# A change to a kernel

A Trainium2 kernel in raw Bass. Each change is traced through the code before it is run; then its result is given, and at the end why.

## The inputs

From the reference program:

~~~python
kernel_name = 'mk_macaron_d4_jaxref_r8_d0d5e8'
~~~

The reference program's inputs, by name, type and shape:

~~~text
L0_attn_src: float32 [16, 256, 128]
L0_attn_Wq: float32 [128, 128]
L0_attn_bq: float32 [128]
L0_attn_Wk: float32 [128, 128]
L0_attn_bk: float32 [128]
L0_attn_Wv: float32 [128, 128]
L0_attn_bv: float32 [128]
L0_attn_Wo: float32 [128, 128]
L0_attn_bo: float32 [128]
L0_ffn_wg: float32 [64, 128]
L0_ffn_shared_w1: float32 [768, 128]
L0_ffn_shared_w2: float32 [128, 384]
L0_ffn_expert_w1: float32 [64, 768, 128]
L0_ffn_expert_w2: float32 [64, 128, 384]
L1_attn_in_W: float32 [128, 128]
L1_attn_in_b: float32 [128]
L1_attn_log_dt: float32 [128]
L1_attn_C: float32 [128, 32, 2]
L1_attn_log_A_real: float32 [128, 32]
L1_attn_A_imag: float32 [128, 32]
L1_attn_D_skip: float32 [128]
L1_attn_glu_W: float32 [256, 128]
L1_attn_glu_b: float32 [256]
L1_attn_out_W: float32 [128, 128]
L1_attn_out_b: float32 [128]
L1_ffn_U1: float32 [128, 32]
L1_ffn_V1: float32 [32, 512]
L1_ffn_b1: float32 [512]
L1_ffn_U2: float32 [512, 32]
L1_ffn_V2: float32 [32, 128]
L1_ffn_b2: float32 [128]
L2_attn_Wq: float32 [128, 128]
L2_attn_Wk: float32 [128, 128]
L2_attn_Wv: float32 [128, 128]
L2_attn_Wo: float32 [128, 128]
L2_attn_global_token_indices: int32 [16]
L2_ffn_W1: float32 [512, 128]
L2_ffn_b1: float32 [512]
L2_ffn_W2: float32 [128, 512]
L2_ffn_b2: float32 [128]
L3_attn_ln_w: float32 [128]
L3_attn_ln_b: float32 [128]
L3_attn_in_proj_w: float32 [512, 128]
L3_attn_conv_w: float32 [256, 1, 4]
L3_attn_conv_b: float32 [256]
L3_attn_x_proj_w: float32 [40, 256]
L3_attn_dt_proj_w: float32 [256, 8]
L3_attn_dt_proj_b: float32 [256]
L3_attn_A_log: float32 [256, 16]
L3_attn_D: float32 [256]
L3_attn_out_proj_w: float32 [128, 256]
L3_ffn_qw: float32 [128, 128]
L3_ffn_qb: float32 [128]
L3_ffn_kw: float32 [128, 32]
L3_ffn_kb: float32 [32]
L3_ffn_vw: float32 [128, 32]
L3_ffn_vb: float32 [32]
L3_ffn_ow: float32 [128, 128]
L3_ffn_ob: float32 [128]
L3_ffn_gate_w: float32 [128, 8]
L3_ffn_w1: float32 [8, 128, 256]
L3_ffn_w2: float32 [8, 256, 128]
L3_ffn_norm1_w: float32 [128]
L3_ffn_norm2_w: float32 [128]
~~~

## The kernel

This version passes the check below. Parts that the changes do not touch are left out, as marked.

~~~python
from contextlib import ExitStack
import concourse.bass as bass
from concourse import mybir
F32 = mybir.dt.float32
BF16 = mybir.dt.bfloat16
U32 = mybir.dt.uint32
I32 = mybir.dt.int32
ALU = mybir.AluOpType
ACT = mybir.ActivationFunctionType
AX_X = mybir.AxisListType.X
P = 128
D = 128
# ... lines 13 to 39 left out
    def bank(self, name, dt=F32):
# ... lines 41 to 214 left out
class Front:
    def __init__(self, ph, c, x, perm=None, norm=True, late=False):
        nc = ph.nc
        self.nc, self.c, self.x, self.norm, self.late = nc, c, x, norm, late
# ... lines 219 to 221 left out
        self.bank = ph.bank("front")
# ... lines 223 to 233 left out
    def dve_rows(self, v, k, p):
# ... lines 235 to 241 left out
        if k == 0 and not self.late:
# ... lines 243 to 246 left out
    def pool_start(self, g):
        if self.norm:
            self.norms.pool(g, 0)
            if not self.late:
# ... lines 251 to 406 left out
        def real(k):
            return 0 <= k < GROUPS
# ... lines 409 to 530 left out
def ternary_ffn(nc, c, name, w):
    with Phase(nc, name) as ph:
# ... lines 533 to 556 left out
                nc.gpsimd.tensor_tensor(tiles4(c.x, k), tiles4(c.x, k), b2[:, :].unsqueeze(1).to_broadcast([P, TPG, D]),
                                        ALU.add).then_inc(biased, 1)
            fr.pool_start(g)
            g.wait_ge(weights, 32)
            nc.gpsimd.tensor_scalar(b2[:, :], b2[:, :], 0.5, None, ALU.mult).then_inc(half, 1)
            g.wait_ge(half, 1)
            for k in range(GROUPS):
                add_bias(k)
            nx.pool(g)
        @block.vector
        def _(v):
            fr.dve_start(v)
            def add(k):
                v.wait_ge(biased, k + 1)
                add_output(nc, c, v, ob, o_done, o_free, k)
            for k in range(-3, GROUPS):
                if 0 <= k + 3 < GROUPS:
                    fr.dve_rows(v, k + 3, (k + 3) % 2)
                if tern and k == -2:
                    for _ in tern.dve(v, ob):
                        pass
                if k >= 0:
                    add(k)
                    follow(v, nx, o_free, k)
        @block.scalar
        def _(a):
            def gelu(k, p, fs):
                for f in fs:
                    a.wait_ge(h_done, 4 * k + f + 1)
                    nc.scalar.activation(hT[p][:, f, :], hb[f][:, :], ACT.Gelu,
                                         bias=b1[:, f:f + 1]).then_inc(gelu_done, 1)
            def group(at):
                if at(1):
                    gelu(at(1)[2], at(1)[1], (0, 1))
                if at(2):
                    fr.act(a, at(2)[2], at(2)[1])
                if at(1):
                    gelu(at(1)[2], at(1)[1], (2, 3))
            fr.act(a, 0, 0)
            fr.act(a, 1, 1)
            a.wait_ge(weights, 32)
            gelu(0, 0, range(4))
            stream(a, GROUPS, 2, group)
        @block.tensor
        def _(pe):
            def hidden(k, p, fs):
                pe.wait_ge(fr.xnT_ready, k + 1)
                for f in fs:
                    if not first(k):
                        pe.wait_ge(gelu_done, 4 * k - 3 + f)
                    nc.tensor.matmul(hb[f][:, :], w1[:, f * P:(f + 1) * P], fr.xnT[p][:, :], start=True,
                                     stop=True).then_inc(h_done, 1)
            def output(k, p, ts):
                if 0 in ts:
                    pe.wait_ge(gelu_done, 4 * k + 4)
                    if not first(k):
                        pe.wait_ge(o_free, k)
                for t in ts:
                    o = ob[:, t * D:(t + 1) * D]
                    for f in range(4):
                        m = nc.tensor.matmul(o, hT[p][:, f, t * P:(t + 1) * P], w2[:, f, :], start=(f == 0),
                                             stop=(f == 3))
                if TPG - 1 in ts:
                    m.then_inc(o_done, 1)
            def group(at):
                i, u, k = at(0)
                if at(1):
                    hidden(at(1)[2], at(1)[1], (0, 1))
                output(k, u, (0, 1))
                if at(2):
                    fr.pe(pe, at(2)[2], at(2)[1])
                if at(1):
                    hidden(at(1)[2], at(1)[1], (2, 3))
                output(k, u, (2, 3))
            fr.pe(pe, 0, 0)
            fr.pe(pe, 1, 1)
            if tern:
                tern.pe(pe, c.ones, ob)
                pe.wait_ge(tern.steps, tern.MADE)
            hidden(0, 0, range(4))
# ... lines 637 to 643 stand in the diff
        self.nc, self.c, self.m, self.source, self.bank = ph.nc, c, m, source, bank
        self.wg = ph.sb("wg", [P, E])
        self.row = [ph.sb(f"row{i}", [P, TPG, m.R]) for i in range(self.DEPTH)]
        self.idx = [ph.sb(f"idx{i}", [P, TPG * K], U32) for i in range(self.DEPTH)]
        self.xT = [ph.sb(f"xT{i}", [P, GT]) for i in range(2)]
        self.read = [ph.sb(f"read{i}", [P, 2, TPG, E]) for i in range(2)]
        self.first_slot = ph.sb("first_slot", [P, E])
        self.gates, self.slot, self.over = (ph.sb(n, [P, TPG, E]) for n in ("gates", "slot", "over"))
        self.top, self.topi, self.topf = ph.sb("top", [P, TPG, 8]), ph.sb("topi", [P, TPG, 8], U32), ph.sb("topf", [P, TPG * K])
        self.slotf, self.total = ph.sb("slotf", [P, TPG * K]), ph.sb("total", [P, TPG])
        self.hot, self.pick = [ph.sb(f"hot{i}", [P, TPG * K, E]) for i in range(2)], ph.sb("pick", [P, TPG * K, E])
        self.mask = ph.sb("mask", [P, TPG, E], BF16)
        self.before = [ph.sb(f"before{i}", [P, TPG, E], BF16) for i in range(2)]
        (self.gate_in, self.consts, self.scaled, self.row_ready, self.fronted, self.xT_ready, self.made, self.copied,
         self.e_ready, self.steps, self.masked, self.before_ready, self.weighed, self.idx_ready, self.rows_free) = (
            ph.sem(n) for n in ("gate_in", "rconsts", "src_ready", "row_ready", "fronted", "xT_ready", "lr_made", "lr_copied",
                                "re_ready", "rsteps", "masked", "before_ready", "weighed", "idx_ready", "rows_free"))
        self.sent = [ph.sem(f"sent{i}") for i in range(2)]
        self.count = 0
        self.paced_until = TILES // 2
    def group(self, b, first):
# ... lines 665 to 672 stand in the diff
        sp.dma_start(self.wg[:, :], w["L3_ffn_gate_w"]).then_inc(self.gate_in, 16)
    def pool_start(self, g):
        g.sem_inc(self.rows_free, self.DEPTH)
        self.last_slot = g.to_reg(SLOTS - 1)
    def pool_row(self, g, n):
        g.wait_ge(self.scaled, TPG * (n + 1))
        if n >= self.DEPTH:
            g.wait_ge(self.sent[n % 2], self.PER * ((n - self.DEPTH) // 2 + 1))
        self.nc.gpsimd.tensor_copy(self.row[n % self.DEPTH][:, :, 0:D], tiles4(self.source, n)).then_inc(self.row_ready, 1)
    def pool_begin(self, g, n):
        g.wait_ge(self.row_ready, n + 1)
        g.wait_ge(self.idx_ready, n + 1)
        if n == 0:
            g.wait_ge(self.m.rows_cleared, self.m.ROWS_CLEARED)
    def pool_tile(self, g, n, t):
        u = n % self.DEPTH
        for j in range(self.K):
            g.indirect_dma_start(out=self.m.rows, out_offset=bass.IndirectOffsetOnAxis(
                ap=self.idx[u][:, self.K * t + j:self.K * t + j + 1], axis=0), in_=self.row[u][:, t, :], in_offset=None,
                bounds_check=self.last_slot, oob_is_err=False).then_inc(self.sent[n % 2], 16)
    def pool_end(self, g, n):
        if n:
            g.wait_ge(self.sent[1 - n % 2], self.PER * ((n + 1) // 2))
            g.sem_inc(self.rows_free, 1)
    def tiles(self, b):
        new, old = self.ranked(b), self.ranked(b - 1)
        half = TPG // 2
        if b >= self.paced_until:
            return [(new, t) for t in range(TPG)] if new is not None else []
        return ([(old, t) for t in range(half, TPG)] if old is not None else []) + (
            [(new, t) for t in range(half)] if new is not None else [])
    def pool(self, g, b, step_done):
        if self.group(b, 4) is not None:
            self.pool_row(g, self.group(b, 4))
        tiles = self.tiles(b)
        for k, (n, t) in enumerate(tiles):
            if t == 0:
                self.pool_begin(g, n)
            if b < self.paced_until:
                g.wait_ge(step_done, 16 * b + (7 + 5 * k if len(tiles) == 2 else 4 + 3 * k))
            self.pool_tile(g, n, t)
            if t == TPG - 1:
                self.pool_end(g, n)
    def step(self, v, ins):
        self.count += 1
        ins.then_inc(self.steps, 1)
        v.wait_ge(self.steps, self.count)
    def dve_start(self, v):
        self.nc.vector.tensor_scalar(self.first_slot[:, :], self.c.expert_id[:, 0:self.E], float(self.CAP), None, ALU.mult
                                     ).then_inc(self.consts, 1)
        self.nc.vector.memset(self.before[0][:, 0, :], 0.0).then_inc(self.consts, 1)
    def spread(self, a):
        return a.unsqueeze(2).to_broadcast([P, TPG, self.E])
    def dve_copy(self, v, b):
        lg, rk = self.group(b, 5), self.ranked(b)
        if lg is None and rk is None:
            return
        k = self.passes(b)
        lo, hi = 0 if lg is not None else 1, 2 if rk is not None else 1
        n = TPG * self.E
        v.wait_ge(self.made, k + 1)
        self.nc.vector.tensor_copy(self.read[k % 2][:, lo:hi, :, :].rearrange("p x t e -> p (x t e)"),
                                   self.bank[:, lo * n:hi * n]).then_inc(self.copied, 1)
    def dve_slots(self, v, b, n):
        V, k, E, K = self.nc.vector, self.passes(b), self.E, self.K
        v.wait_ge(self.copied, k + 1)
        if n == 0:
            v.wait_ge(self.consts, 2)
        r3 = self.read[k % 2][:, 1, :, :]
        V.tensor_scalar(self.over[:, :, :], r3, float(self.CAP), FAR, ALU.is_ge, ALU.mult)
        self.step(v, V.tensor_tensor(self.slot[:, :, :], r3, self.first_slot[:, :].unsqueeze(1).to_broadcast([P, TPG, E]),
                                     ALU.add))
        self.step(v, V.tensor_tensor(self.slot[:, :, :], self.slot[:, :, :], self.over[:, :, :], ALU.add))
        self.step(v, V.tensor_tensor(self.pick[:, :, :].rearrange("p (t j) e -> p t j e", t=TPG),
                                     self.hot[n % 2][:, :, :].rearrange("p (t j) e -> p t j e", t=TPG),
                                     self.slot[:, :, :].unsqueeze(2).to_broadcast([P, TPG, K, E]), ALU.mult))
        self.step(v, V.tensor_reduce(self.slotf[:, :], self.pick[:, :, :], AX_X, ALU.add))
        V.tensor_copy(self.idx[n % self.DEPTH][:, :], self.slotf[:, :]).then_inc(self.idx_ready, 1)
    def dve_gates(self, v, n):
        V = self.nc.vector
        v.wait_ge(self.e_ready, n + 1)
        self.step(v, V.tensor_scalar(self.gates[:, :, :], self.gates[:, :, :], 1.0, None, ALU.add))
        self.step(v, V.reciprocal(self.gates[:, :, :], self.gates[:, :, :]))
        for t in range(TPG):
            ins = V.max(self.top[:, t, :], self.gates[:, t, :])
        self.step(v, ins)
        for t in range(TPG):
            ins = V.max_index(self.topi[:, t, :], self.top[:, t, :], self.gates[:, t, :])
        self.step(v, ins)
    def dve_choose(self, v, n):
        V, u, E, K = self.nc.vector, n % 2, self.E, self.K
        hot = self.hot[u]
        self.step(v, V.tensor_copy(self.topf[:, :].rearrange("p (t j) -> p t j", t=TPG), self.topi[:, :, 0:K]))
        self.step(v, V.tensor_tensor(hot[:, :, :], self.c.expert_id[:, 0:E].unsqueeze(1).to_broadcast([P, TPG * K, E]),
                                     self.topf[:, :].unsqueeze(2).to_broadcast([P, TPG * K, E]), ALU.is_equal))
        h4 = hot[:, :, :].rearrange("p (t j) e -> p t j e", t=TPG)
        with self.nc.allow_low_precision("zeros and ones, counts up to 32"):
            V.tensor_tensor(self.mask[:, :, :], h4[:, :, 0, :], h4[:, :, 1, :], ALU.add).then_inc(self.masked, 1)
            v.wait_ge(self.masked, n + 1)
            if n == 0:
                v.wait_ge(self.consts, 2)
            for t in range(TPG):
                nxt = self.before[u][:, t + 1, :] if t + 1 < TPG else self.before[1 - u][:, 0, :]
                ins = V.tensor_tensor(nxt, self.before[u][:, t, :], self.mask[:, t, :], ALU.add)
                if t + 1 < TPG:
                    self.step(v, ins)
            ins.then_inc(self.before_ready, 1)
    def dve_weights(self, v, n):
        V, u, E = self.nc.vector, n % self.DEPTH, self.E
        self.step(v, V.tensor_reduce(self.total[:, :], self.top[:, :, 0:self.K], AX_X, ALU.add))
        self.step(v, V.tensor_scalar(self.total[:, :], self.total[:, :], 1e-6, None, ALU.add))
        self.step(v, V.reciprocal(self.total[:, :], self.total[:, :]))
        v.wait_ge(self.rows_free, n + 1)
        V.tensor_tensor(self.row[u][:, :, D:D + E], self.gates[:, :, :], self.spread(self.total[:, :]), ALU.mult
                        ).then_inc(self.weighed, 1)
        second = self.hot[n % 2][:, :, :].rearrange("p (t j) e -> p t j e", t=TPG)[:, :, 1, :]
# ... lines 789 to 794 stand in the diff
            if u == 3:
# ... lines 796 to 803 stand in the diff
            a.wait_ge(self.fronted, n + 1)
            self.nc.scalar.activation(self.xT[n % 2][:, :], self.bank[:, :], ACT.Copy).then_inc(self.xT_ready, 1)
    def act_exp(self, a, b):
        n = self.group(b, 5)
        if n is not None:
            k = self.passes(b)
            a.wait_ge(self.copied, k + 1)
            if n:
                a.wait_ge(self.weighed, n)
            self.nc.scalar.activation(self.gates[:, :, :], self.read[k % 2][:, 0, :, :], ACT.Exp, scale=-1.0
                                      ).then_inc(self.e_ready, 1)
    def pe_front(self, pe, n):
        pe.wait_ge(self.scaled, TPG * (n + 1))
        for t in range(TPG):
            ins = self.nc.tensor.transpose(self.bank[:, t * P:(t + 1) * P], self.source[:, TPG * n + t, :], self.c.ident[:, :])
        ins.then_inc(self.fronted, 1)
    def pe_choose(self, pe, lg, rk):
        w = TPG * self.E
        if lg is not None:
            if lg == 0:
                pe.wait_ge(self.gate_in, 16)
            pe.wait_ge(self.xT_ready, lg + 1)
            for t in range(TPG):
                ins = self.nc.tensor.matmul(self.bank[:, t * self.E:(t + 1) * self.E], self.xT[lg % 2][:, t * P:(t + 1) * P],
                                            self.wg[:, :], start=True, stop=True)
        if rk is not None:
            pe.wait_ge(self.before_ready, rk + 1)
            self.nc.tensor.matmul(self.bank[:, w:2 * w], self.c.ones_b[:, :],
                                  self.before[rk % 2][:, :, :].rearrange("p t e -> p (t e)"), start=True, stop=False)
            ins = self.nc.tensor.matmul(self.bank[:, w:2 * w], self.c.below_b[:, :],
                                        self.mask[:, :, :].rearrange("p t e -> p (t e)"), start=False, stop=True)
        ins.then_inc(self.made, 1)
    def pe(self, pe, b):
        if self.group(b, 5) is not None or self.ranked(b) is not None:
            self.pe_choose(pe, self.group(b, 5), self.ranked(b))
        elif self.group(b, 4) is not None:
            self.pe_front(pe, self.group(b, 4))
    def pe_read(self, pe, b):
        if self.group(b, 5) is not None or self.ranked(b) is not None:
            pe.wait_ge(self.copied, self.passes(b + 1))
            if self.group(b, 4) is not None:
                self.pe_front(pe, self.group(b, 4))
        elif self.group(b, 4) is not None:
            pe.wait_ge(self.xT_ready, self.group(b, 4) + 1)
    def pe_turned(self, pe, b):
        if self.ranked(b) is not None and self.group(b, 4) is not None:
            pe.wait_ge(self.xT_ready, self.group(b, 4) + 1)
    AFTER = 5
class FullAttention:
    NB, SUBS, LEAD, NX = 16, 8, 14, 7
    DK = 8
    def __init__(self, ph, c, wq, wk, wv, wo, bq=None, bk=None, bv=None, bo=None, addend=None, kept=None):
        def ring(name, n, shape, dt=F32):
            return [ph.sb(f"{name}{i}", shape, dt) for i in range(n)]
        self.nc, self.c, self.ph = ph.nc, c, ph
        self.wq, self.wk, self.wv, self.wo, self.bq, self.bk, self.bv, self.bo = wq, wk, wv, wo, bq, bk, bv, bo
        self.addend, self.kept = addend, kept
        self.LAG, self.NP = (3, 12) if kept is None else (5, 16)
        T = 2 * P
        self.norms = Norms(ph, c, 2)
        self.shift = ph.sb("shift", [P, TILES])
        self.xn, self.xnT = ring("xn", 2, [P, 2, D]), ph.sb("xnT", [P, T])
        self.xb = ring("xb", self.NX, [P, 2, D]) if bo is not None else None
        self.qkT = ring("qkT", 2, [P, 2, T])
        self.qk = ring("qk", 4, [P, 4, 2, T])
        self.va = ring("va", 4, [P, 2, 16, 32])
        self.mx, self.mxT = ring("mx", 3, [P, 2, 16]), ring("mxT", 2, [16, T])
        self.none = ph.sb("none", [16, T])
        self.pT = ring("pT", self.NP, [P, 512])
        self.oU, self.rz = ph.sb("oU", [P, 512]), ph.sb("rz", [P, 16, 2])
        self.on, self.oT = ph.sb("on", [P, T]), ph.sb("oT", [P, T])
        self.junk = ph.sb("junk", [P, 4, T]) if addend is not None else None
        self.sb_ = [ph.bank(f"s{i}") for i in range(3)]
        self.eb = [ph.bank(f"e{i}") for i in range(3)]
        self.acc, self.pb = ph.bank("acc"), ph.bank("misc")
        self.first_made = ph.sem("first_made")
        (self.made, self.shift_ready, self.rows, self.xb_ready, self.turned, self.xnT_ready, self.qk_done,
         self.qkT_ready, self.qk_in, self.v_done, self.v_ready) = (
            ph.sem(s) for s in ("made", "shift_ready", "rows", "xb_ready", "turned", "xnT_ready", "qk_done",
                                "qkT_ready", "qk_in", "v_done", "v_ready"))
# ... lines 884 to 890 left out
    def blocks(self):
        return range(-4, self.NB + (self.r.AFTER if self.r else 1))
# ... lines 893 to 896 left out
    def real(self, b):
        return 0 <= b < self.NB
    def inside(self, f):
        return 0 <= f < 16 * self.NB
    def early(self, f):
        return 0 <= f < 2 * self.LEAD
    def score_bank(self, f):
        return (self.sb_ + self.eb)[f % 6] if self.early(f) else self.sb_[f % 3]
    def late(self, f):
        return 16 * self.NB - 2 * self.LEAD <= f < 16 * self.NB
    def prob_bank(self, f):
        if not self.late(f):
            return self.eb[f % 3]
        t = f - (16 * self.NB - 2 * self.LEAD)
        return (self.sb_[(16 * self.NB + t) % 3] if t % 6 < 3 else self.eb[f % 3])
# ... lines 912 to 965 left out
    def sp(self, sp):
        for b in range(-3, self.NB):
# ... lines 968 to 1049 left out
    def dve(self, v, finish, more=None, early=None):
# ... lines 1051 to 1056 left out
        if early:
            early()
# ... lines 1059 to 1136 left out
    def act(self, a, more=None):
        for b, u in self.steps():
# ... lines 1139 to 1155 left out
            late = 16 * b + 2 * u - 1
            if 0 <= late < 16 * self.NB and self.on_vector(late):
                self.act_late_probs(a, late)
# ... lines 1159 to 1181 left out
    def pe_maxima(self, pe, n):
        pe.wait_ge(self.mx_ready, 16 * (n + 1))
        pe.wait_ge(self.qkT_ready, 2 * min(n + 3, self.NB))
        if n + 2 >= self.NB:
# ... lines 1186 to 1189 left out
    def pe_turn(self, pe, n):
        pe.wait_ge(self.acc_read, n + 1)
        pe.wait_ge(self.v_ready, min(n + 5, self.NB))
        pe.wait_ge(self.mt_ready, min(n + 3, self.NB))
        if n + 4 >= self.NB and n:
# ... lines 1195 to 1218 left out
    def pe_scores(self, pe, f, q):
# ... lines 1220 to 1223 left out
        if q == 0 and f >= (6 if self.early(f) else 3):
            pe.wait_ge(self.mx_ready, f - (5 if self.early(f) else 2))
# ... lines 1226 to 1231 left out
    def pe_probs(self, pe, f, q):
# ... lines 1233 to 1236 left out
        t = f - (16 * self.NB - 2 * self.LEAD)
        if q == 0 and 0 <= t < 3:
            pe.wait_ge(self.mx_ready, 16 * self.NB - 2 + t)
        elif q == 0 and f >= 3:
            at = f - (6 if self.late(f) else 3)
# ... lines 1242 to 1275 left out
    def pe_slot(self, pe, f, g):
        if self.inside(f - 1) and not self.early(f - 1):
            self.pe_scores(pe, f - 1, 1)
        if self.inside(g - 1) and not self.late(g - 1):
            self.pe_probs(pe, g - 1, 1)
        if self.inside(f) and not self.early(f):
            self.pe_scores(pe, f, 0)
        if self.inside(g) and not self.late(g):
            self.pe_probs(pe, g, 0)
    def pe_four(self, pe, g):
        f = g + 2 * self.LEAD
        if self.early(f):
# ... lines 1288 to 1290 left out
        if self.late(g):
# ... lines 1292 to 1294 left out
    def pe(self, pe, weights, others=None):
        for b, u in self.steps():
# ... lines 1297 to 1306 left out
            if self.r and u == 1 and b >= 4:
                pe.wait_ge(self.xnT_ready, min(b + 4, self.NB))
                pe.wait_ge(self.finished, min(b - 1, self.NB))
# ... lines 1310 to 1480 left out
class Routing:
    E, K, CAP, F = 64, 8, 160, 3
    DEPTH = 8
# ... lines 1484 to 1486 left out
    def __init__(self, ph, c, m, front, logits, hidden, out, kept=GROUPS):
# ... lines 1488 to 1492 left out
        self.row = [ph.sb(f"row{i}", [P, TPG, m.R]) for i in range(self.DEPTH)]
        self.idx = [ph.sb(f"idx{i}", [P, TPG, self.K], U32) for i in range(self.DEPTH)]
        self.full = [ph.sb(f"full{i}", [P, 1], I32) for i in range(self.DEPTH)]
# ... lines 1496 to 1502 left out
        self.before = [ph.sb(f"before{i}", [P, TPG, E], BF16) for i in range(2)]
# ... lines 1504 to 1517 left out
        self.early = [ph.sem(f"early{i}") for i in range(2)]
# ... lines 1519 to 1522 left out
    def pool_start(self, g):
        g.sem_inc(self.rows_free, self.DEPTH)
        self.last_slot = g.to_reg(SLOTS - 1)
    def pool_scatter(self, g, n, sent):
        u = n % self.DEPTH
# ... lines 1528 to 1532 left out
    def pool_send(self, g, n):
# ... lines 1534 to 1537 left out
        if n < self.SURE:
            self.pool_scatter(g, n, self.early[n % 2])
            if n:
                g.wait_ge(self.early[1 - n % 2], self.PER * ((n + 1) // 2))
# ... lines 1542 to 1544 left out
        least = g.value_load(self.full[n % self.DEPTH][0:1, 0:1], min_val=0, max_val=TOKENS)
# ... lines 1546 to 1548 left out
        if n == self.SURE:
            g.wait_ge(self.early[1 - self.SURE % 2], self.PER * ((self.SURE + 1) // 2))
# ... lines 1551 to 1572 left out
    def dve_rows(self, v, n):
        a, u = TPG * n, n % self.DEPTH
# ... lines 1575 to 1610 left out
    def dve_weights(self, v, n):
        V, u, E = self.nc.vector, n % self.DEPTH, self.E
        self.step(v, V.tensor_reduce(self.total[:, :], self.top[:, :, :], AX_X, ALU.add))
        self.step(v, V.tensor_scalar(self.total[:, :], self.total[:, :], 2.0 ** -23, None, ALU.max))
        self.step(v, V.reciprocal(self.total[:, :], self.total[:, :]))
        V.tensor_tensor(self.row[u][:, :, D:D + E], self.gates[:, :, :], self.spread(self.total[:, :]), ALU.mult)
        V.tensor_copy(self.row[u][:, :, D + E:], self.c.token_id[:, TPG * n:TPG * (n + 1)].unsqueeze(2))
    def dve_slots(self, v, n):
        V, u, E = self.nc.vector, n % self.DEPTH, self.E
# ... lines 1620 to 1667 left out
    def pe_front(self, pe, n):
# ... lines 1669 to 1671 left out
        for t in range(TPG):
            ins = self.nc.tensor.transpose(self.front[:, t * P:(t + 1) * P], self.row[n % self.DEPTH][:, t, 0:D],
# ... lines 1674 to 1717 left out
class BlockAttention:
    NB, DK, B = 16, 16, 64
# ... lines 1720 to 1752 left out
    def real(self, b):
        return 0 <= b < self.NB
# ... lines 1755 to 1770 left out
    def steps(self):
        return range(-5, self.NB + GROUPS + 2)
    def group(self, b, first):
        g, odd = divmod(b - first, 2)
        return g if not odd and 0 <= g < GROUPS else None
    def shared(self, b):
        k = b - self.NB - 1
# ... lines 1778 to 1789 left out
    def sp(self, sp):
        for b in range(-4, self.NB):
# ... lines 1792 to 1851 left out
    def dve(self, v):
# ... lines 1853 to 1857 left out
        for b in self.steps():
# ... lines 1859 to 1875 left out
            if to_choose is not None:
                r.dve_choose(v, to_choose)
                r.dve_weights(v, to_choose)
# ... lines 1879 to 1967 left out
    def pe_strips(self, n, which):
        B = self.B
# ... lines 1970 to 1986 left out
    def pe_probs(self, pe, n):
        pe.wait_ge(self.mx_in[n % 2], self.MX_IN * (n // 2 + 1))
        pe.wait_ge(self.mx_ready, 4 * min(n + 3, self.NB))
        if n + 2 >= self.NB:
# ... lines 1991 to 2002 left out
    def pe_turn(self, pe, n):
        pe.wait_ge(self.acc_read, 2 * (n + 1))
        pe.wait_ge(self.mt_ready, min(n + 3, self.NB))
# ... lines 2006 to 2028 left out
    def pe_weigh(self, pe, n):
        B = self.B
# ... lines 2031 to 2050 left out
    def pe_out(self, pe, n):
        pe.wait_ge(self.oT_ready, n + 1)
        pe.wait_ge(self.mt_ready, min(n + 4, self.NB))
# ... lines 2054 to 2056 left out
    def pe(self, pe, weights, others):
        r = self.r
        for b in self.steps():
# ... lines 2060 to 2089 left out
            if self.shared(b) is not None:
                if self.shared(b) == 0:
                    pe.wait_ge(self.p_ready, 4 * self.NB)
                    pe.wait_ge(self.v_ready, self.NB)
                    pe.wait_ge(self.finished, self.NB)
# ... lines 2095 to 2101 left out
        at = BlockAttention(ph, c, wq, wk, wv, wo, bqs, bk, bv[:, :, :].rearrange("p t d -> p (t d)"), bo)
        at.r = Routing(ph, c, m, *at.acc, (at.strip[0:2], at.strip[2:4]), (at.fb, at.pb))
# ... lines 2104 to 2187 left out
def window_attention(nc, c, name, w):
    with Phase(nc, name) as ph:
# ... lines 2190 to 2194 left out
        at = FullAttention(ph, c, wq, wk, wv, wo, addend=mask.addend, kept=mask.kept)
        weights = ph.sem("weights")
        nx = Following(ph, c, [(2 * n, 2 * n + 1) for n in range(at.NB - 1)], HEAD)
# ... lines 2198 to 2214 left out
        def _(v):
# ... lines 2216 to 2218 left out
            def more(b, u):
# ... lines 2220 to 2224 left out
                if (b, u) == (at.NB - 2, 4):
# ... lines 2226 to 2268 left out
def routing_alone(nc, c, name, w, m, mats, kernel):
    with Phase(nc, name) as ph:
# ... lines 2271 to 2275 left out
        late, c.x_late = c.x_late, False
# ... lines 2277 to 2292 left out
        def _(v):
            def rows(n):
                if late and n < 2:
# ... lines 2296 to 2307 left out
            for n in range(GROUPS):
# ... lines 2309 to 2315 left out
                r.dve_weights(v, n)
# ... lines 2317 to 2370 left out
        S = A * sub
# ... lines 2372 to 2520 left out
def combine(nc, c, name, tables):
    with Phase(nc, name) as ph:
        DEPTH = 4
        acc = [ph.sb(f"acc{i}", [P, TABLES, GT]) for i in range(DEPTH)]
        s01 = [ph.sb(f"s01{i}", [P, GT]) for i in range(2)]
        loaded = [ph.sem(f"loaded{i}") for i in range(DEPTH)]
# ... lines 2527 to 2530 left out
        def _(sp):
            def load(i, u):
                k = DEPTH * i + u
                if not isinstance(k, int) or k >= DEPTH:
                    sp.wait_ge(free, k - DEPTH + 1)
# ... lines 2536 to 2539 left out
            for u in range(DEPTH):
                load(0, u)
            with sp.Fori(1, GROUPS // DEPTH) as i:
                for u in range(DEPTH):
# ... lines 2544 to 2548 left out
        def _(v):
# ... lines 2550 to 2573 left out
            stream(v, GROUPS, DEPTH, step)
# ... lines 2575 to 2577 left out
        both = [ph.sb(f"both{k}", [P, TPG, 2, D]) for k in range(GROUPS)]
# ... lines 2579 to 2662 left out
        mats = Matrices(outer, w["L0_ffn_expert_w1"], w["L0_ffn_expert_w2"], 6, 3, 4)
        block_attention(nc, c, attention, w, m, mats)
        experts(nc, c, name + "e", w, m, mats, 64, 6, 3, 2, True)
    combine(nc, c, name + "c", m.tables)
def gqa_moe(nc, c, name, w, out=None):
    m = c.mixtures[name]
    with ExitStack() as ctx:
        src = ctx.enter_context(nc.sbuf_tensor(name + "_src", [P, TILES, D], F32))
        with Phase(nc, name + "m") as outer:
            mats = Matrices(outer, w["L3_ffn_w1"], w["L3_ffn_w2"], 2, 2, 8)
            grouped_attention(nc, c, name + "a", w, src, m, mats)
            experts(nc, c, name + "e", w, m, mats, 8, 2, 2, 2, False, sub=P, U=10, unroll=20)
        combine_normed(nc, c, name + "c", m, src, "L3_ffn_norm2_w", w, out)
def grouped_attention(nc, c, name, w, src, m, mats):
    with Phase(nc, name) as ph:
        wq, wk, wv, wo = (ph.sb(s, [P, D]) for s in ("wq", "wk", "wv", "wo"))
        bq, bqs, bk = ph.sb("bq", [P, 1]), ph.sb("bqs", [P, 1]), ph.sb("bk", [P, 1])
        bv, bo, nw = ph.sb("bv", [P, 2, D]), ph.sb("bo", [P, D]), ph.sb("nw", [P, D])
        at = FullAttention(ph, c, wq, wk, wv, wo, bq=bqs, bk=bk, bv=bv[:, :, :].rearrange("p t d -> p (t d)"), bo=bo)
        sg = [ph.sb(f"sg{i}", [P, 2, D]) for i in range(2)]
        sq, ss = ph.sb("sq", [P, 2, D]), ph.sb("ss", [P, 2])
        rms = [Rsqrt(ph, c, n, 2) for n in ("rms", "rms_late")]
        LATE = at.NB - 2
        at.r = RoutingApart(ph, c, m, src, at.pb)
        weights, others, ready, squared = (ph.sem(n) for n in ("weights", "others", "ready", "squared"))
        OTHERS = 96
        block = ph.block(drained=False)
        def of(n):
            return (rms[0], n) if n < LATE else (rms[1], n - LATE)
        @block.sync
        def _(sp):
            for dst, s in ((bq, "qb"), (bk, "kb"), (wq, "qw"), (wk, "kw")):
                sp.dma_start(dst[:], w["L3_ffn_" + s]).then_inc(weights, 16)
            for dst, s in ((wv, "vw"), (wo, "ow")):
                sp.dma_start(dst[:], w["L3_ffn_" + s]).then_inc(others, 16)
            sp.dma_start(bo[:, :], w["L3_ffn_ob"][0, :].partition_broadcast(P)).then_inc(others, 16)
            for t in range(2):
                sp.dma_start(bv[:, t, :], w["L3_ffn_vb"][0, :].partition_broadcast(P)).then_inc(others, 16)
            sp.dma_start(nw[:, :], w["L3_ffn_norm1_w"][0, :].partition_broadcast(P)).then_inc(others, 16)
            at.r.sp(sp, w)
            at.sp(sp)
            mats.load_first(sp)
        @block.gpsimd
        def _(g):
            at.pool_setup(g)
            at.norms.pool(g, 0)
            g.wait_ge(others, OTHERS)
            at.r.pool_start(g)
            def more(b):
                if at.real(b - 2) and b - 2 < LATE:
                    rms[0].pool(g, b - 2)
                at.r.pool(g, b, at.e_done)
            at.pool(g, more)
            for n in range(2):
                g.wait_ge(at.r.sent[n], at.r.PER * (GROUPS // 2))
        @block.vector
        def _(v):
            def scale_bias():
                v.wait_ge(weights, 64)
                nc.vector.tensor_scalar(bqs[:, :], bq[:, :], at.DK ** -0.5, None, ALU.mult).then_inc(ready, 1)
            def finish(v, n, o):
                if n >= 2:
                    v.wait_ge(squared, n - 1)
                v.wait_ge(at.xb_ready, n + 1)
                nc.vector.tensor_tensor(sg[n % 2][:, :, :], o, at.xb[n % at.NX][:, :, :],
                                        ALU.add).then_inc(at.finished, 1)
            def root(n):
                v.wait_ge(squared, n + 1)
                r, k = of(n)
                r.dve(v, ss[:, :], k, 1.0 / D, RMS_EPS)
                if n >= LATE:
                    r.dve_newton(v, k)
            def scale(n):
                r, k = of(n)
                v.wait_ge(r.solved, k + 1)
                for t in range(2):
                    nc.vector.scalar_tensor_tensor(out=src[:, 2 * n + t:2 * n + t + 1, :],
                                                   in0=sg[n % 2][:, t:t + 1, :], scalar=r.y[:, t:t + 1],
                                                   in1=nw[:, :].unsqueeze(1), op0=ALU.mult, op1=ALU.mult
                                                   ).then_inc(at.r.scaled, 1)
# ... lines 2743 to 2749 stand in the diff
        @block.scalar
        def _(a):
            def squares(n):
                a.wait_ge(at.finished, n + 1)
                if n:
                    r, k = of(n - 1)
                    a.wait_ge(r.seeded, k + 1)
                for t in range(2):
                    m = nc.scalar.activation(sq[:, t, :], sg[n % 2][:, t, :], ACT.Square, accum_out=ss[:, t:t + 1])
                m.then_inc(squared, 1)
            def more(b, u):
                if (b, u) == (-3, 0):
                    a.wait_ge(weights, 64)
                    a.wait_ge(ready, 1)
                if u == 0 and at.real(b - 2):
                    squares(b - 2)
            at.act(a, more)
        @block.tensor
        def _(pe):
            at.pe(pe, (weights, 64), (others, OTHERS))
class Convolution:
    CH, RING = 8, 12
    CHUNKS = D // CH
    def __init__(self, ph, kz):
        self.nc, self.kz = ph.nc, kz
        self.u = ph.sb("u", [P, D, 48])
        self.yT = ph.sb("yT", [P, TILES, P])
        self.top = [ph.sb(f"top{i}", [P, self.CH, SEQ]) for i in range(self.RING)]
        self.loaded = [ph.sem(f"loaded{i}") for i in range(self.CHUNKS)]
    def load(self, sp, s):
        src = self.kz[self.CH * s:self.CH * s + self.CH, 0:1]
        src = bass.AP(tensor=src.tensor, offset=src.offset, ap=[[1, P], [W_KZ, self.CH], [1, SEQ]])
        sp.dma_start(self.top[s % self.RING][:, :, :], src).then_inc(self.loaded[s], 16)
def s4d(nc, c, name, w):
    if name not in c.kz_of:
        with Phase(nc, name + "k") as ph:
            state_kernel_alone(nc, c, ph, name, w)
    with Phase(nc, name) as outer:
        cv = Convolution(outer, c.kz_of[name])
        s4d_input(nc, c, name + "i", w, cv)
        s4d_mix(nc, c, name + "t", w, cv)
def state_kernel_alone(nc, c, ph, name, w):
    c.kz_of[name] = nc.dram_tensor(f"{name}_kernel", (D, W_KZ), F32, kind="Internal").ap()
    sk = StateKernel(ph, w, c.kz_of[name])
    block = ph.block()
    @block.sync
    def _(sp):
        sk.sp_load(sp)
        sk.sp_store(sp)
    @block.gpsimd
    def _(g):
        sk.pool(g)
    @block.scalar
    def _(a):
        sk.act_rates(a)
        sk.act_lengths(a)
        sk.act_angles(a)
    @block.vector
    def _(v):
        for _ in sk.steps(v):
            pass
def s4d_input(nc, c, name, w, cv):
    with Phase(nc, name) as ph:
        win, bin_, bo = ph.sb("win", [P, D]), ph.sb("bin", [P, D]), ph.sb("bo", [P, D])
        fr = Front(ph, c, c.x, perm=c.mirror)
        ub = [ph.bank(f"u{i}") for i in range(2)]
        weights, u_done, u_ready, x_ready, blank = (
            ph.sem(s) for s in ("weights", "u_done", "u_ready", "x_ready", "blank"))
        block = ph.block()
        @block.sync
        def _(sp):
            sp.dma_start(win[:, :], w["L1_attn_in_W"]).then_inc(weights, 16)
            for dst, src in ((bin_, "in_b"), (bo, "out_b")):
                sp.dma_start(dst[:, :], w["L1_attn_" + src][0, :].partition_broadcast(P)).then_inc(weights, 16)
            for s in range(cv.RING):
                cv.load(sp, s)
        @block.gpsimd
        def _(g):
            fr.pool_start(g)
            nc.gpsimd.memset(cv.u[:, :, 0:16], 0.0).then_inc(blank, 1)
# ... lines 2830 to 2880 left out
def s4d_mix(nc, c, name, w, cv):
    with Phase(nc, name) as ph:
        wg, wo, bg = ph.sb("wg", [P, 2 * D]), ph.sb("wo", [P, D]), ph.sb("bg", [P, 2])
        yb = [ph.bank(f"y{i}") for i in range(2)]
        DEPTH = 4
        ys = [ph.sb(f"ys{i}", [P, 4, P]) for i in range(DEPTH)]
        sg, vT = ([ph.sb(f"{n}{i}", [P, GT]) for i in range(2)] for n in ("sg", "vT"))
        zb, ob = [[ph.bank(f"z{i}{j}") for j in range(2)] for i in range(2)], [ph.bank(f"o{i}") for i in range(2)]
        moved = [ph.sem(f"moved{i}") for i in range(DEPTH)]
# ... lines 2890 to 2898 left out
        def move(eng, n, places):
            for g in places:
                ch = 16 * n + 4 * g
                eng.dma_start(cv.yT[ch:ch + 4, :, :], ys[n % DEPTH][:, g, :]).then_inc(moved[n % DEPTH], 16)
# ... lines 2903 to 2942 left out
        def _(a):
            for n in range(BANKS):
                a.wait_ge(y_done, n + 1)
                if n >= DEPTH:
                    a.wait_ge(moved[n % DEPTH], 64 * (n // DEPTH))
                nc.scalar.activation(ys[n % DEPTH][:, :, :].rearrange("p g t -> p (g t)"), yb[n % 2][:, :], ACT.Gelu
# ... lines 2949 to 2960 left out
        def _(pe):
# ... lines 2962 to 2994 left out
            for i in range(DEPTH):
                pe.wait_ge(moved[i], 64 * BANKS // DEPTH)
# ... lines 2997 to 3579 left out
~~~

## The check

Each version is built for the chip and then run in the instruction-level simulator with its race detector on. The run must end, and the outputs must be finite and agree with the reference within bounds. A version can fail by a data race, a semaphore race, a deadlock, NaN or inf, wrong values, a read of memory that it has not written, or a refusal by the build. The simulator fills memory that was never written with NaN and refuses most reads of bytes that still belong to an earlier tile.

## Change 1, to the kernel above

~~~diff
--- before.py
+++ after.py
@@ -637,7 +637,7 @@
             stream(pe, GROUPS, 2, group)
 class RoutingApart:
     E, K, CAP = 8, 2, 1280
-    DEPTH, LATE = 4, 4
+    DEPTH = 4
     PER = 16 * TPG * K
     def __init__(self, ph, c, m, source, bank):
         E, K = self.E, self.K
@@ -665,8 +665,7 @@
         g, odd = divmod(b - first, 2)
         return g if not odd and 0 <= g < GROUPS else None
     def ranked(self, b):
-        early, late = self.group(b, 7), self.group(b, 6)
-        return early if early is not None and early < self.LATE else late if late is not None and late >= self.LATE else None
+        return self.group(b, 6)
     def passes(self, b):
         return sum(self.group(a, 5) is not None or self.ranked(a) is not None for a in range(b))
     def sp(self, sp, w):
@@ -789,6 +788,8 @@
         token = self.c.token_id[:, TPG * n:TPG * (n + 1)].unsqueeze(2).to_broadcast([P, TPG, E])
         V.scalar_tensor_tensor(self.row[u][:, :, D + E:], token, 2.0, second, ALU.mult, ALU.add)
     def dve(self, v, b, u):
+        if u == 0 and self.group(b, 6) is not None:
+            self.dve_weights(v, self.group(b, 6))
         if u == 2 and self.ranked(b) is not None:
             self.dve_slots(v, b, self.ranked(b))
         if self.group(b, 5) is not None:
@@ -796,8 +797,6 @@
                 self.dve_gates(v, self.group(b, 5))
             if u == 4:
                 self.dve_choose(v, self.group(b, 5))
-            if u == 6:
-                self.dve_weights(v, self.group(b, 5))
     def act_front(self, a, b):
         n = self.group(b, 4)
         if n is not None:
@@ -2743,7 +2742,7 @@
             def more(b, u):
                 if u == 1 and at.real(b - 2):
                     root(b - 2)
-                if u == 5 and at.real(b - 2):
+                if u == (6 if b < at.NB else 5) and at.real(b - 2):
                     scale(b - 2)
             at.r.dve_start(v)
             at.dve(v, finish, more, scale_bias)
~~~

### Trace

1. Hunks, in order.
   - `DEPTH, LATE = 4, 4` becomes `DEPTH = 4`; ring sizes of `row` and `idx` stay.
   - `ranked(b)` becomes `self.group(b, 6)`. Groups 0 to 3 move from b=2n+7 to b=2n+6. It touches `passes`, `made`, `copied`, `read`, `tiles`, and bank `pb`.
   - `dve_weights(n)` moves from b=2n+5, u=6 to b=2n+6, u=0. It touches `row`, `total`, `hot`, `top`, `gates`, `rows_free`, `weighed`.
   - `scale(b - 2)` moves from u=5 to u=6 while b < NB. It touches `src`, `sg`, `r.y`, `scaled`.

2. Constant removed: is `LATE` still read? The only printed `self.LATE` uses in `RoutingApart` were in `ranked`. `grouped_attention` has its own local `LATE = at.NB - 2`. Nothing printed dangles.

3. Pass numbering. NB is 16 with two tiles a block, so TILES=32, TPG=4, GROUPS=8. New passes: b=5 logits 0 (k=0), b=6 rank 0 (k=1), b=7 logits 1 (k=2), up to b=19 logits 7 and b=20 rank 7. `blocks()` ends at 20 with `AFTER = 5`, so the last rank exists. PE, ACT and DVE all count with the same `passes`, and `made`/`copied` each rise once per pass.

4. Can `read[k % 2]` be overwritten early? Copy k=2 at b=7 overwrites `read[0]`, read by the exp of group 0. `dve_gates(0)` at b=5 waited `e_ready` 1, so that read ended. `read[1]` is read by `dve_slots` on DVE; its following `step` waits cover completion. Closed.

5. Mask and `before`. The rank of group n reads them on PE at b=2n+6; `dve_choose(n+1)` rewrites them at b=2n+7, u=4, after `dve_slots(n)` waited `copied` for the rank pass, which followed `made`. Closed.

6. Moved weights: inputs alive? `top` and `hot` of group n come from b=2n+5, u=3 or 4, with steps. ACT overwrites `gates` for n+1 only after waiting for `weighed` n+1; weights n issue at b=2n+6, before that exp at b=2n+7. `hot[n % 2]` is next written by choose n+2. Does the scatter see finished row columns? `pool_begin` waits only `idx_ready`, but the last `idx` copy comes after four stepped waits in `dve_slots`, issued behind the weights; the Trainium skill calls VectorE's queue strict FIFO, and those completions stand between. The order weights-before-slots is kept, so `rows_free` still guards `idx` too.

7. `rows_free`: starts at 4; weights 4 at b=14 need 5. `pool_end(0)` adds none; `pool_end(1)` runs at b=9, giving 5. Weights 7 at b=20 need 8, given by `pool_end(4)` at b=15. No cycle.

8. Scatter pacing. b=6 sends group 0 tiles 0,1 with waits 103 and 108; b=7 sends tiles 2,3. b=14 and 15 send group 4; b=16 sends all of 5. No half is lost at `paced_until` = 16. Before group n+2 raises `sent[n % 2]`, `pool_end(n+1)` has waited group n's full count. Row 4 at b=12 waits for group 0, sent by b=7. At b=6 Pool waits `idx_ready` 1 from DVE u=2 of the same block, after `more(b)` already ran the rms work. Where `rows_cleared` rises is left out.

9. `scale` at u=6: `solved` comes from `rms[0].pool(b - 2)`, ahead of the pacing waits in Pool's `more`. PE and Pool read block b-3 at even b, scaled in the previous block. `sg` and `y` are next rewritten in later blocks: the next `root` is at b+1, u=1. Drain blocks stay at u=5.

10. Bank `pb`. For even b=6 to 12 PE now takes `pe_choose`, then `pe_read` waits `copied` and issues `pe_front`, and `pe_turned` waits `xT_ready`. Before, the front ran in `pe` and `pe_read` waited `xT_ready`. Does attention write `pb` between `pe_read` and `pe_turned`? The positions are in left-out lines 1310-1480. The printed guard waits `xnT_ready` min(b+4, NB) and `finished` before, and the `pe_turned` condition already covers any ranked even block. Blocks 14, 16 and 18 used this path before, but with no later attention front, so this stays open without showing a fault.

11. Weighing: every moved producer keeps its wait, counts agree, no operand form changes. The riskiest access is `pe_front` writing `pb` at early even blocks, closed on the printed side by `pe.wait_ge(self.copied, self.passes(b + 1))` and by `pe_turned`'s `xT_ready` wait. A bank race there is the main alternative. The forecast is a pass.

Verdict before the run: it passes the check (chance of passing: 72 in 100).

### Result

The version failed with a data race.

~~~text
PsumBankConflict: PSUM bank conflict (core 0): Activation READ(l3f1a_misc) and the earlier PE WRITE(l3f1a_misc) both use PSUM bank 7, partitions 0-31, and nothing orders them: the earlier instruction is PE instruction #8394 and engine Activation is only synchronized with PE instructions through #8389.
Prior Instruction I-23076 :  PE Matmult out=[dt.float32@l3f1a_misc_set+256:[[512, 32], [1, 256]]] in=[dt.float32@l3f1a_xnT_set:[[256, 128], [1, 256]], dt.float32@l3f1a_wk_set:[[128, 128], [1, 32]]] start_tensor_calc=True stop_tensor_calc=True tile_size=(128, 32) tile_position=(0, 0) 
Current Instruction I-21086 : ACT Activation wait:S[l3f1a_fronted]>=2 out=[dt.float32@l3f1a_xT1_set:[[512, 128], [1, 512]]] in=[dt.float32@l3f1a_misc_set:[[512, 128], [1, 512]], 0, 1, 0] func=ActivationFunctionType.Copy  update:S[l3f1a_xT_ready]++1
~~~

## Trying a fix

The prior instruction, PE #8394, is a matmul of `xnT` with `wk` into `misc`, the bank `pb`. The current one is ACT's `act_front(1)`, waiting for `fronted` 2, which orders it only after PE #8389, likely the last transpose. Group 1 is fronted at b=6. The new `ranked(6)` is 0, so `pe_read` takes its first branch: it waits `copied`, issues `pe_front(1)` and returns. The attention's projection, likely placed before `pe_turned`, then overwrites `pb` unread. Formerly `ranked(6)` was None and `pe_read` waited `xT_ready` 2. Step 10 left this open; `return self.group(b, 6)` set it off, at b=6 to 12. The wait belongs behind `pe_front` inside `pe_read`, the last printed point before the write. Blocks 14, 16 and 18 already used the short path, so they keep it.

~~~diff
--- before.py
+++ after.py
@@ -843,4 +843,6 @@
             if self.group(b, 4) is not None:
                 self.pe_front(pe, self.group(b, 4))
+                if b < self.paced_until - 2:
+                    pe.wait_ge(self.xT_ready, self.group(b, 4) + 1)
         elif self.group(b, 4) is not None:
             pe.wait_ge(self.xT_ready, self.group(b, 4) + 1)
~~~

At b=6, 8, 10 and 12 PE now leaves `pe_read` only after ACT has copied the front, as before the change. The ACT read was ordered only through PE #8389, so it needs no later PE work, and the new wait should not deadlock at b=6. The later wait in `pe_turned` becomes redundant there. What remains is a cycle through left-out waits in another block, or a fault in the moved weights or scale that this one hid. Chance of passing: 80 in 100.

The patched version passed the check.

The pass confirms that an `xT_ready` wait inside `pe_read` supplies the missing order; the patched version was not run on a chip. It cures the fault and keeps every move of the change. PE gives up running on during ACT's copy at b=6, 8, 10 and 12. "Overwrites `pb` unread" says too much for a chip: the message shows the PE write as the earlier of the two in the simulated run, and beyond that only missing order. That b=8 to 12 also raced, and where the projection stands, rest on left-out lines. The same wait without the bound on `b` was not tried.

## Why change 1 failed

The rule comes from the message: a PE write and an Activation read of one PSUM bank on the same 32-partition quadrant need an order. Before the change, rank at even blocks began at b=14, so at b=6 `pe` issued the front and `pe_read` held PE until the copy. On a chip the matmul could replace columns 256 to 511 on partitions 0-31 before they are copied; the Trainium skill's PSUM page says an overlap raises `PSUM_COLLISION` and can spoil reads.

The trace in hindsight. Step 10 went wrong, and step 11 repeated it. Step 10 asked about attention writes "between `pe_read` and `pe_turned`", then said "the `pe_turned` condition already covers any ranked even block". That wait protects only what follows it. Also, `copied` in `pe_read` orders the earlier rank result, not the transposes that `pe_front` issues after it, so step 11's "closed on the printed side" does not hold.

Step 10 had even noted that blocks 14, 16 and 18 took this path "with no later attention front". The deleted `LATE = 4` starts the path exactly at 6 + 2*4 = 14, and `min(b + 4, self.NB)` still rises at each of b=6 to 12, so attention's fronts were likely not over there. That, with `pe_read` losing `xT_ready`, told against the pass.

Step 6's "waits only `idx_ready`" leaves out the `row_ready` wait in `pool_begin`, which does not change its result.

To carry over. When a change moves work into an earlier block and so switches a shared PSUM bank to another branch, find the wait for the read of what that branch last wrote into the bank, and check that it comes before the next write there. Ask what a deleted cutoff such as `LATE` kept apart.
